# A change to a kernel

A Trainium2 kernel in raw Bass. Each change is traced through the code before it is run; then its result is given, and at the end why.

## The reference

~~~python
import numpy as np
import jax
import jax.numpy as jnp
def _softmax(x, axis=-1):
    return jax.nn.softmax(x, axis=axis)
def _gelu(x):
    return jax.nn.gelu(x, approximate=True)
def _silu(x):
    return jax.nn.silu(x)
def _sigmoid(x):
    return jax.nn.sigmoid(x)
def _layernorm(x, axis=-1, eps=1e-5):
    m = jnp.mean(x, axis=axis, keepdims=True)
    v = jnp.var(x, axis=axis, keepdims=True)
    return (x - m) / jnp.sqrt(v + eps)
def _scatter_add(tgt, idx, src, axis=0):
    return tgt.at[idx].add(src)
def _segment_sum(src, seg, n):
    return jax.ops.segment_sum(src, seg, n)
kernel_name = 'mk_adj_resnorm_d1_adj_256_312fcc'
def setup_inputs(seed: int = 0):
    np.random.seed(seed)
    _w = jnp.asarray
    def _rec_inputs():
        import jax
        import jax.numpy as jnp
        _gk = jax.random.key(seed)
        x = -0.0005207 + 1.001 * jax.random.normal(jax.random.fold_in(_gk, 1), (8192, 256), jnp.float32)
        _w = (1.0 + jnp.arange(8192, dtype=jnp.float32)) ** -0.5
        _w = _w / _w.mean()
        _pij = jnp.clip(0.00390625 * _w[:, None] * _w[None, :], 0.0, 1.0)
        _a = jax.random.uniform(jax.random.fold_in(_gk, 2), (8192, 8192)) < _pij
        adj = _a.astype(jnp.int32)
        return x, adj
    x, adj = _rec_inputs()
    def _L0_gnn_setup():
        import jax, jax.numpy as jnp
        import numpy as np
        N_NODES = 8192
        IN_F = 256
        OUT_F = 256
        ALPHA = 0.2
        key = jax.random.key(seed)
        k1, k2, k3, k4 = jax.random.split(key, 4)
        X = jax.random.normal(k1, (N_NODES, IN_F), dtype=jnp.float32)
        A = jax.random.randint(k2, (N_NODES, N_NODES), 0, 2, dtype=jnp.int32)
        W = jax.random.normal(k3, (OUT_F, IN_F), dtype=jnp.float32) * (1.0 / np.sqrt(IN_F))
        r = jax.random.normal(k4, (2 * OUT_F, 1), dtype=jnp.float32)
        return {'X': X, 'A': A, 'W': W, 'r': r}
    _L0_gnn_all = _L0_gnn_setup()
    _L0_gnn_in = {k: v for k, v in _L0_gnn_all.items() if k in ('W', 'r', )}
    del _L0_gnn_all
    return {
        "x": x,
        "adj": adj,
        "L0_gnn_W": _L0_gnn_in["W"],
        "L0_gnn_r": _L0_gnn_in["r"],
    }
def reference(x, adj, L0_gnn_W, L0_gnn_r):
    import jax
    import jax.numpy as jnp
    def _L0_gnn_ref(X, A, W, r):
        import jax, jax.numpy as jnp
        import numpy as np
        N_NODES = 8192
        IN_F = 256
        OUT_F = 256
        ALPHA = 0.2
        Wh = X @ W.T
        F_out = Wh.shape[-1]
        r_src = r[:F_out, 0]
        r_dst = r[F_out:, 0]
        s_i = Wh @ r_src
        s_j = Wh @ r_dst
        e = s_i[:, None] + s_j[None, :]
        e = jnp.where(e >= 0, e, ALPHA * e)
        e = jnp.where(A == 0, -jnp.inf, e)
        attention = jax.nn.softmax(e, axis=1)
        output = attention @ Wh
        return jax.nn.gelu(output, approximate=False)
    x = _layernorm(x + _L0_gnn_ref(x, adj, L0_gnn_W, L0_gnn_r), axis=-1)
    return x
_drawn_inputs = setup_inputs
def setup_inputs(seed=0):
    import zlib
    import numpy as np
    out = dict(_drawn_inputs(seed))
    spreads = {}
    factors = {}
    for name, (base, spread) in spreads.items():
        noise = np.random.default_rng([zlib.crc32(name.encode()), seed]).standard_normal(out[name].shape)
        drawn = base * np.exp(spread * noise) if base else spread * noise
        out[name] = jnp.asarray(drawn.astype(out[name].dtype))
    for name, factor in factors.items():
        out[name] = (out[name] * factor).astype(out[name].dtype)
    return out
~~~

## The kernel

This version passes the check below. Parts that the changes do not touch are left out, as marked.

~~~python
import concourse.bass as bass
from concourse import mybir
from contextlib import ExitStack
F32 = mybir.dt.float32
I32 = mybir.dt.int32
ALU = mybir.AluOpType
ACT = mybir.ActivationFunctionType
AX = mybir.AxisListType
P = 128
ALPHA = 0.2
EPS = 1e-5
REDUCE_MAX = bass.bass_isa.ReduceOp.max
BANK = 512
BF16 = mybir.dt.bfloat16
U8 = mybir.dt.uint8
F32R = mybir.dt.float32r
U32 = mybir.dt.uint32
# ... lines 18 to 24 stand in the diff
    FOUT = W.shape[0]
    NC = N // P
    NB = N // BANK
    NAH = NB // 2
    RT = BANK // P
    PC = 8
    CP = NC // PC
    GP = CP // 2
    GB = GP * PC
    KT = FIN // P
    OT = FOUT // P
    HC = FOUT + 2
    ctx = ExitStack()
    with ctx:
        def sb(name, shape, dt=F32):
            return ctx.enter_context(nc.sbuf_tensor(name, shape, dt))
        def sem(name):
            return sems.enter_context(nc.semaphore(name))
# ... lines 43 to 63 stand in the diff
        adj_in = sb("adj_in", [P, 2, 16, 256], BF16)
        gates = sb("gates", [P, 2, 16, 256], U8)
        gatesT = sb("gatesT", [P, 2, BANK], U32)
        R_row = sb("R_row", [P, 2, BANK])
        P_hi = sb("P_hi", [P, 2, 2, BANK], F32R)
        P_lo = sb("P_lo", [P, 2, 2, BANK], F32R)
        x_res = sb("x_res", [P, RT, FIN])
        x_in = [Pw[0][:], Pw[1][:], Pw[2][:], x_res[:].rearrange("p (s r) f -> p s (r f)", r=2)]
# ... lines 72 to 78 left out
        stats = sb("stats", [P, RT, 6])
        moments = sb("moments", [P, RT, 2])
        var_e = sb("var_e", [P, RT])
        rstd = sb("rstd", [P, RT])
# ... lines 83 to 88 stand in the diff
        spread = y[0:32, 2:4, :].rearrange("p u (g n) -> p (u g) n", n=32)
        ps_s = [acc[0][:, j, 0:4] for j in range(2)]
        ps_row = acc[0][:, 0, :]
        ps_Rt = acc[0][0:NC, 1, 0:P]
        zeros = R_row[:, 0, 0:2 * P]
        gate_of = gatesT[:].bitcast(U8).rearrange("p b (i r) -> p b r i", r=4)
        hi_read = P_hi[:].bitcast(F32)
        WV_hi_read = WV_hi[:].bitcast(F32)
        s_w = sem("w_loaded")
        s_r = sem("r_loaded")
        s_warm = sem("zeros_ready")
# ... lines 100 to 115 stand in the diff
        s_rcut = sem("row_cut")
        s_R0 = sem("first_row_ready")
        s_fit = sem("fit_step")
        s_vh = sem("v_hi_ready")
        s_vl = sem("v_lo_ready")
        s_s = sem("s_copied")
        s_red = sem("local_maxima")
        s_top = sem("global_maxima")
        s_dve = sem("vector_step")
        s_cut = sem("s_i_cut_ready")
        s_flag = sem("flag_ready")
# ... lines 127 to 140 left out
        s_rden = sem("rden_ready")
        s_g = sem("gelu_done")
# ... lines 143 to 156 left out
        s_st = sem("out_stored")
        x_m = x.rearrange("(a n q e) f -> n a q (e f)", a=4, n=NC // 4, q=32, e=4)
# ... lines 159 to 161 left out
        def applies(eng, body):
            body()
            eng.wait_ge(s_flag, 1)
        def on_sync(sp):
            sp.sem_inc(s_st, 1)
            sp.dma_start(w_in[:], W.rearrange("(t p) k -> p t k", p=P)).then_inc(s_w, 16)
            sp.dma_start(r_in[:], r.rearrange("(u p) a -> p (u a)", p=P),
                         allow_slow_non_contiguous=True).then_inc(s_r, 16)
            for n in range(NC // 4):
                if n >= 4:
                    sp.wait_ge(s_xT, 2 * (n - 4) + 2)
                for a in range(4):
                    sp.dma_start(x_in[n % 4][32 * a:32 * a + 32].rearrange("p s f -> p (s f)"),
                                 x_m[n, a]).then_inc(s_x[n % 4], 16)
# ... lines 176 to 181 left out
            def main():
# ... lines 183 to 197 left out
                sp.wait_ge(s_sq, RT * (NB - 1))
                load_x(NAH - 1, 1)
                store(NAH - 1, 0)
                for u in range(RT):
                    if u < RT // 2:
                        sp.wait_ge(s_o, RT * (NB - 1) + u + 1)
# ... lines 204 to 206 left out
                sp.wait_ge(s_st, 16 * RT * NB + 1)
            applies(sp, main)
            sp.drain().then_inc(s_done, 1)
        NP = NC // 2
        def on_gpsimd(pool):
# ... lines 212 to 214 left out
            nc.gpsimd.memset(ident[:], 0.0).then_inc(s_const, 1)
            pool.wait_ge(s_const, 1)
            nc.gpsimd.affine_select(out=ident[:], in_=ident[:], compare_op=ALU.not_equal, fill=1.0,
# ... lines 218 to 223 left out
            pool.wait_ge(s_xT, 8)
            load(0, 0, 0, 1)
            pool.wait_ge(s_gate, GP)
# ... lines 227 to 246 stand in the diff
                    for u in range(RT):
                        pool.dma_start(y[:, u, :], x_t[ah // 2, ah % 2, r_, u], accum_op=ALU.add).then_inc(s_y, 16)
                def mean(e):
                    pool.wait_ge(s_sum, RT * e + RT)
                    nc.gpsimd.tensor_tensor(n_mean[:], sums[:], consts[:, 2, :], ALU.mult).then_inc(s_mean, 1)
                def scale_bias(e):
                    pool.wait_ge(s_sq, RT * e + RT)
                    nc.gpsimd.tensor_tensor(var[:], squares[:], consts[:, 3, :], ALU.mult).then_inc(s_pool, 1)
                    pool.wait_ge(s_pool, 3 * e + 1)
                    nc.gpsimd.tensor_tensor(var_e[:], var[:], consts[:, 1, :], ALU.add).then_inc(s_pool, 1)
# ... lines 257 to 259 left out
                    nc.gpsimd.tensor_tensor(bias[:], n_mean[:], rstd[:], ALU.mult).then_inc(s_bias, 1)
                def block_loads(ah, r_, first=0, before=True):
                    t = 2 * ah + r_
                    for c in range(first, PC):
                        pool.wait_ge(s_gate, GP * PC * t + GP * (c - 1))
                        load(ah, r_, c // 2, c % 2)
                        if before and c == 4:
                            residual(ah if r_ == 1 else ah - 1, 1 - r_, t - 1)
                        if before and c == 6:
                            mean(t - 1)
                        if before and c == 7:
                            scale_bias(t - 1)
                block_loads(0, 0, first=4, before=False)
                block_loads(0, 1)
# ... lines 274 to 279 stand in the diff
            pool.drain().then_inc(s_done, 1)
        def on_scalar(act):
# ... lines 282 to 295 stand in the diff
                act.wait_ge(s_v, j + 1)
                for r_ in range(2):
# ... lines 298 to 305 stand in the diff
            def late_high_part(k):
# ... lines 307 to 319 stand in the diff
                    if j == 16:
                        act.wait_ge(s_adj[1], 64)
                    gate((j - 8) // 8, (j - 8) // 2 % GP)
            act.wait_ge(s_v, NP - 2)
            nc.scalar.copy(WV_hi[:, 0:NC - 4, FOUT], V[:, 0:NC - 4]).then_inc(s_vh, 1)
            act.wait_ge(s_s, NP)
            nc.scalar.activation(V[:, NC - 4:NC], S[:, NC - 4:NC, 1], ACT.Exp, scale=ALPHA).then_inc(s_v, 1)
            act.wait_ge(s_v, NP - 1)
            nc.scalar.copy(WV_hi[:, NC - 4:NC, FOUT], V[:, NC - 4:NC]).then_inc(s_vh, 1)
            act.wait_ge(s_dve, 2)
            nc.scalar.activation(X[:], S[:, :, 1], ACT.Exp, bias=shift[:], scale=1.0 - ALPHA).then_inc(s_X, 1)
            act.wait_ge(s_rcut, 1)
            nc.scalar.activation(R_row[:, 0, :], R_row[:, 0, :], ACT.Exp, bias=shift[:], scale=ALPHA - 1.0).then_inc(s_R0, 1)
            act.wait_ge(s_cut, 1)
            nc.scalar.activation(Rc[:].rearrange("p (r m) -> p m r", r=4),
                                 s_i_cut[:].rearrange("p (m r) -> p m r", r=4),
                                 ACT.Exp, bias=shift[:], scale=ALPHA - 1.0).then_inc(s_Rc, 1)
            act.wait_ge(s_wh, NP - 1)
            late_high_part(NC - 4)
            late_high_part(NC - 3)
            act.wait_ge(s_Rt, 1)
            nc.scalar.copy(Rt, ps_Rt).then_inc(s_Rtc, 1)
            def main():
                def gelu(e, r_, u):
                    if u == 0:
                        act.wait_ge(s_rden, e + 1)
                        act.wait_ge(s_st, 16 * RT * e + 1)
                    nc.scalar.activation(y[:, u, :], acc[r_][:, u, 0:FOUT], ACT.Gelu,
                                         scale=rden[:, u:u + 1]).then_inc(s_g, 1)
                def row_sums(e, r_, u):
                    if u == 0:
                        act.wait_ge(s_y, 16 * RT * e + 16 * RT)
                    nc.scalar.activation(x_res[:, u, :], y[:, u, :], ACT.Identity,
                                         accum_out=sums[:, u:u + 1]).then_inc(s_sum, 1)
                def row_squares(e, r_, u):
                    if u == 0:
                        act.wait_ge(s_mean, e + 1)
                    nc.scalar.activation(x_res[:, u, :], y[:, u, :], ACT.Square, bias=n_mean[:, u:u + 1],
                                         accum_out=squares[:, u:u + 1]).then_inc(s_sq, 1)
                def scaled(e, r_, u):
                    if u == 0:
                        act.wait_ge(s_bias, e + 1)
# ... lines 362 to 368 stand in the diff
                        if ahead:
                            act.wait_ge(s_adj[1 - c % 2], 64 * (PC // 2 * t + c // 2) + 64 * (1 + c % 2))
                            act.wait_ge(s_mask, PC * t + c)
                        for u in range(GP):
                            G = GB * t + GP * c + u
                            if ahead:
# ... lines 375 to 389 stand in the diff
                row_block(NAH - 1, 0)
                row_block(NAH - 1, 1, last=True)
                for u in range(RT):
                    gelu(NB - 1, 1, u)
                for u in range(RT // 2):
                    scaled(NB - 1, 1, u)
            applies(act, main)
            act.drain().then_inc(s_done, 1)
        def on_vector(dve):
# ... lines 399 to 403 left out
            def copy_s(j):
                dve.wait_ge(s_hi0, 2 * j + 2)
                nc.vector.tensor_copy(S[:, 2 * j:2 * j + 2, :], ps_wh[j % 3][:, :, FOUT:FOUT + 2]).then_inc(s_s, 1)
            def copy_late_s(j):
                dve.wait_ge(s_s2, j - (NP - 2) + 1)
                nc.vector.tensor_copy(S[:, 2 * j:2 * j + 2, :], ps_s[j % 2].rearrange("p (r c) -> p r c", c=2)).then_inc(s_s, 1)
            def low_part_of(k):
                dve.wait_ge(s_hi0, k + 1)
# ... lines 412 to 452 stand in the diff
            nc.vector.tensor_scalar(shift[:], top[:, 0:1], -1.0, LEVEL, ALU.mult, ALU.add).then_inc(s_dve, 1)
            dve.wait_ge(s_dve, 2)
            dve.wait_ge(s_row, 1)
# ... lines 456 to 458 left out
            nc.vector.tensor_tensor(WV_hi[:, 0:NC - 4, FOUT + 1], V[:, 0:NC - 4], WV_hi_read[:, 0:NC - 4, FOUT],
                                    ALU.subtract).then_inc(s_vl, 1)
            dve.wait_ge(s_X, 1)
            def late_part(n):
                if 1 <= n <= 4:
                    low_part_of(NC - 5 + n)
                if n == 5:
                    dve.wait_ge(s_vh, 2)
                    nc.vector.tensor_tensor(WV_hi[:, NC - 4:NC, FOUT + 1], V[:, NC - 4:NC],
                                            WV_hi_read[:, NC - 4:NC, FOUT], ALU.subtract).then_inc(s_vl, 1)
            def main():
                def weights(n, r_, cp, i, u, first):
                    if not first:
                        dve.wait_ge(s_lo, GP * n + (u - 3))
                    for par in range(2):
                        k = CP * (2 * cp + i) + 2 * u + par
                        last = nc.vector.scalar_tensor_tensor(out=Pw[u][:, par, :], in0=R_row[:, r_, :],
                                                              scalar=X[:, bass.ds(k, 1)], in1=gate_of[:, u // 2, 2 * (u % 2) + par, :],
                                                              op0=ALU.max, op1=ALU.mult)
                    last.then_inc(s_p, 1)
                def low_part(G, u):
                    dve.wait_ge(s_hi, G + 1)
                    dve.wait_ge(s_free, G + 1)
                    nc.vector.tensor_tensor(P_lo[:, u % 2], Pw[u][:], hi_read[:, u % 2],
                                            ALU.subtract).then_inc(s_lo, 1)
                def piece(ah, r_, cp, i, first=False, den_of=None, late=False):
                    t = 2 * ah + r_
                    n = PC * t + 2 * cp + i
                    if not first:
                        dve.wait_ge(s_p, GP * n)
                        transpose_piece(n, i)
                        low_part(GP * n - 1, GP - 1)
# ... lines 491 to 496 stand in the diff
                            late_part(2 * cp + i)
                        if den_of is not None and u == 1:
                            dve.wait_ge(s_free, GB * den_of + GB + 2)
                            nc.vector.tensor_reduce(den[:], acc[1 - r_][:, :, FOUT:HC], AX.X, ALU.add).then_inc(s_den, 1)
                        if den_of is not None and u == 2:
                            dve.wait_ge(s_den, den_of + 1)
                            nc.vector.reciprocal(rden[:], den[:]).then_inc(s_rden, 1)
                def row_block(ah, r_, before=True):
                    t = 2 * ah + r_
                    e = t - 1 if before else None
                    if not before:
                        dve.wait_ge(s_R0, 1)
                        for n in range(PC):
                            piece(ah, r_, n // 2, n % 2, first=n == 0, late=True)
                        return
                    dve.wait_ge(s_Rld[r_], 16 * ah + 16 * r_)
                    piece(ah, r_, 0, 0, den_of=e)
                    piece(ah, r_, 0, 1)
                    with dve.Fori(1, PC // 2) as cp:
                        piece(ah, r_, cp, 0)
                        piece(ah, r_, cp, 1)
                row_block(0, 0, before=False)
                row_block(0, 1)
                with dve.Fori(1, NAH) as ah:
                    for r_ in range(2):
                        row_block(ah, r_)
                low_part(GB * NB - 1, GP - 1)
                dve.wait_ge(s_free, GB * NB + 2)
                nc.vector.tensor_reduce(den[:], acc[1][:, :, FOUT:HC], AX.X, ALU.add).then_inc(s_den, 1)
                dve.wait_ge(s_den, NB)
                nc.vector.reciprocal(rden[:], den[:]).then_inc(s_rden, 1)
                dve.wait_ge(s_xr, 16 * RT)
                for u in range(RT):
                    dve.wait_ge(s_g, RT * (NB + 1) + u + 1)
                    nc.vector.tensor_tensor(y[:, u, :], y[:, u, :], x_res[:, u, :], ALU.add).then_inc(s_lasty, 1)
# ... lines 532 to 536 left out
                nc.vector.tensor_scalar(var_e[:], moments[:, :, 1], EPS, None, ALU.add).then_inc(s_lastvar, 1)
                dve.wait_ge(s_lastrs, 1)
                nc.vector.scalar_tensor_tensor(out=bias[:], in0=moments[:, :, 0], scalar=-1.0, in1=rstd[:],
                                               op0=ALU.mult, op1=ALU.mult).then_inc(s_bias, 1)
                dve.wait_ge(s_bias, NB)
# ... lines 542 to 547 stand in the diff
            pe.sem_inc(s_free, 2)
            pe.wait_ge(s_warm, 1)
            for _ in range(4):
                nc.tensor.matmul(acc[1][:, 3, 0:2 * P], zeros[:, 0:P], zeros, start=True, stop=True)
            pe.wait_ge(s_w, 16)
# ... lines 553 to 568 stand in the diff
                for r_ in range(2):
                    for k in range(KT):
                        last = nc.tensor.transpose(ps_xT[j % 2][:, bass.ts(KT * r_ + k, P)],
                                                   x_in[n % 4][:, j % 2, bass.ts(KT * r_ + k, P)], ident[:])
# ... lines 573 to 602 stand in the diff
            pe.wait_ge(s_const, 3)
            nc.tensor.matmul(ps_row, ones, spread.rearrange("p g n -> p (g n)"), start=True, stop=True).then_inc(s_row, 1)
# ... lines 605 to 613 stand in the diff
                def piece(ah, r_, c, first=False, final=False):
                    for u in range(GP):
                        G = GB * (2 * ah + r_) + GP * c + u
                        pe.wait_ge(s_hi, G + 1)
                        for par in range(2):
                            k = CP * c + 2 * u + par
                            for v in range(RT):
                                nc.tensor.matmul(acc[r_][:, v, 0:HC], P_hi[:, u % 2, par, bass.ts(v, P)],
                                                 WV_hi[:, k, :], start=(first and u == 0 and par == 0),
                                                 stop=False)
                                nc.tensor.matmul(acc[r_][:, v, 0:FOUT], P_hi[:, u % 2, par, bass.ts(v, P)],
                                                 WV_lo[:, k, :], start=False, stop=False)
                        pe.wait_ge(s_lo, G + 1)
                        for par in range(2):
                            k = CP * c + 2 * u + par
                            for v in range(RT):
                                last = nc.tensor.matmul(acc[r_][:, v, 0:HC], P_lo[:, u % 2, par, bass.ts(v, P)],
                                                        WV_hi[:, k, :], start=False,
                                                        stop=(final and u == GP - 1 and par == 1))
                        last.then_inc(s_free, 1)
                with pe.Fori(0, NAH) as ah:
                    for r_ in range(2):
                        pe.wait_ge(s_g, 8 * ah + (4 * r_ + 4))
                        piece(ah, r_, 0, first=True)
                        with pe.Fori(1, PC - 1) as c:
                            piece(ah, r_, c)
# ... lines 640 to 645 stand in the diff
def general_path(nc, sems, x, adj, W, r, out, taken, s_done):
    N, FIN = x.shape
    FOUT = W.shape[0]
    NT = N // P
    KT = FIN // P
    OT = FOUT // P
# ... lines 652 to 654 left out
    with ctx:
        def sb(name, shape, dt=F32):
            return ctx.enter_context(nc.sbuf_tensor("g_" + name, shape, dt))
        def pb(name, shape):
            return ctx.enter_context(nc.psum_tensor("g_" + name, shape, F32))
        def sem(name):
            return sems.enter_context(nc.semaphore("g_" + name))
        ident = sb("ident", [P, P])
        ones = sb("ones", [P, P])
        w_in = sb("w_in", [P, OT, FIN])
        r_in = sb("r_in", [P, 2 * OT])
        w_ext = sb("w_ext", [P, KT, FOUT + 2])
        x_in = sb("x_in", [P, FIN])
        xT = sb("xT", [P, KT, P])
        Wh = sb("Wh", [P, NT, FOUT + 1])
        S = sb("S", [P, NT, 2])
# ... lines 671 to 676 left out
        ET = sb("ET", [P, 2, BANK])
# ... lines 678 to 688 left out
        s_w = sem("w_loaded")
        s_const = sem("const_ready")
        s_wT = sem("w_transposed")
        s_wTc = sem("w_copied")
        s_wr = sem("w_r_product")
        s_ext = sem("w_ext_ready")
        s_x = sem("x_loaded")
        s_xT = sem("x_transposed")
        s_xTc = sem("x_copied")
        s_wh = sem("wh_product")
# ... lines 699 to 712 left out
        s_g = sem("gelu_done")
# ... lines 714 to 716 left out
        s_st = sem("out_stored")
        def branch(eng, body):
            flag = eng.value_load(taken[0:1, 0:1], min_val=0, max_val=1)
# ... lines 720 to 722 left out
        def on_sync(sp):
            def body():
                for count in (s_st,):
                    sp.sem_inc(count, 1)
                sp.dma_start(w_in[:], W.rearrange("(t p) k -> p t k", p=P)).then_inc(s_w, 16)
                sp.dma_start(r_in[:], r.rearrange("(u p) a -> p (u a)", p=P),
                             allow_slow_non_contiguous=True).then_inc(s_w, 16)
                with sp.Fori(0, NT) as t:
                    sp.wait_ge(s_xT, t + 1)
                    sp.dma_start(x_in[:], x[bass.ts(t, P), :]).then_inc(s_x, 16)
                with sp.Fori(0, NT) as t:
                    sp.wait_ge(s_pm, t + 1)
                    sp.dma_start(A[:], adj[bass.ts(t, P), :]).then_inc(s_adj, 16)
                    sp.wait_ge(s_o, t + 1)
                    sp.dma_start(xres[:], x[bass.ts(t, P), :]).then_inc(s_xr, 16)
                    sp.wait_ge(s_o, t + 1 + 1)
                    sp.dma_start(out[bass.ts(t, P), :], o[:]).then_inc(s_st, 16)
                sp.wait_ge(s_st, 16 * NT + 1)
            branch(sp, body)
        def on_gpsimd(pool):
            def body():
                nc.gpsimd.memset(ident[:], 0.0).then_inc(s_const, 1)
# ... lines 745 to 748 left out
                nc.gpsimd.affine_select(out=ident[:], in_=ident[:], compare_op=ALU.not_equal, fill=1.0,
# ... lines 750 to 754 left out
        def on_scalar(act):
            def body():
                for count in (s_whc, s_row_ok, s_cp,):
                    act.sem_inc(count, 1)
                for g in range(KT):
                    act.wait_ge(s_wT, g + 1)
                    nc.scalar.copy(w_ext[:, g, 0:FOUT], ps_t[g % 2][:, 0:FOUT]).then_inc(s_wTc, 1)
                act.wait_ge(s_wr, 1)
                nc.scalar.copy(w_ext[:, :, FOUT:FOUT + 2],
                               ps_a[:, 0:2 * KT].rearrange("p (k c) -> p k c", c=2)).then_inc(s_ext, 1)
                with act.Fori(0, NT) as t:
                    act.wait_ge(s_xT, t + 1 + 1)
                    nc.scalar.copy(xT[:], ps_t[0][:, 0:FIN].rearrange("p (k m) -> p k m", m=P)).then_inc(s_xTc, 1)
                    act.wait_ge(s_wh, t + 1)
                    nc.scalar.copy(Wh[:, t, 0:FOUT], ps_a[:, 0:FOUT])
                    nc.scalar.copy(S[:, t, :], ps_a[:, FOUT:FOUT + 2]).then_inc(s_whc, 1)
                with act.Fori(0, NT) as t:
                    act.wait_ge(s_bc, t + 1 + 1)
                    nc.scalar.copy(s_row[:, bass.ts(t, P)], ps_b[:, 0:P]).then_inc(s_row_ok, 1)
                with act.Fori(0, NT) as t:
                    act.wait_ge(s_lg, t + 1)
                    nc.scalar.activation(E[:], E[:], ACT.Exp).then_inc(s_exp, 1)
                    for g in range(NG):
# ... lines 778 to 780 left out
                        nc.scalar.copy(ET[:, g % 2, :], ps_t[g % 2][:]).then_inc(s_cp, 1)
                    act.wait_ge(s_h, t + 1 + 1)
                    nc.scalar.activation(y[:], h[:], ACT.Gelu).then_inc(s_g, 1)
            branch(act, body)
        def on_vector(dve):
            def body():
                for count in (s_pm, s_h, s_o,):
                    dve.sem_inc(count, 1)
                with dve.Fori(0, NT) as t:
# ... lines 790 to 792 left out
                    nc.vector.tensor_scalar(diag[:], ident[:], S[:, t, 1:2], None, ALU.mult).then_inc(s_dg, 1)
                dve.wait_ge(s_row_ok, NT + 1)
                nc.vector.tensor_reduce(s_min[:], s_row[:], AX.X, ALU.min).then_inc(s_dve, 1)
                dve.wait_ge(s_dve, 1)
                with dve.Fori(0, NT) as t:
# ... lines 798 to 805 left out
                    link(nc.vector.tensor_scalar(E[:], s_row[:], s_min[:], None, ALU.subtract))
                    link(nc.vector.scalar_tensor_tensor(out=E[:], in0=A[:], scalar=0.0, in1=E[:],
                                                        op0=ALU.not_equal, op1=ALU.mult))
                    link(nc.vector.tensor_reduce(row_max[:, 0:1], E[:], AX.X, ALU.max))
                    link(nc.vector.tensor_scalar(row_max[:, 1:2], row_max[:, 0:1], s_min[:], S[:, t, 0:1],
                                                 ALU.add, ALU.add))
                    link(nc.vector.scalar_tensor_tensor(out=row_max[:, 2:3], in0=row_max[:, 1:2], scalar=ALPHA,
# ... lines 813 to 816 left out
                    nc.vector.tensor_scalar(E[:], E[:], row_max[:, 2:3], 1.0, ALU.subtract, ALU.min).then_inc(s_lg, 1)
                    dve.wait_ge(s_exp, t + 1)
                    nc.vector.scalar_tensor_tensor(out=E[:], in0=A[:], scalar=0.0, in1=E[:],
                                                   op0=ALU.not_equal, op1=ALU.mult).then_inc(s_pm, 1)
                    dve.wait_ge(s_mm, NG * t + NG)
                    link(nc.vector.reciprocal(den[:], ps_a[:, FOUT:FOUT + 1]))
                    nc.vector.tensor_scalar(h[:], ps_a[:, 0:FOUT], den[:], None, ALU.mult).then_inc(s_h, 1)
                    dve.wait_ge(s_g, t + 1)
# ... lines 825 to 831 left out
                    nc.vector.tensor_scalar(mv[:, 1:2], mv[:, 1:2], 1.0 / FOUT, EPS, ALU.mult, ALU.add).then_inc(s_y, 1)
                    dve.wait_ge(s_rs, t + 1)
                    dve.wait_ge(s_st, 16 * t + 1)
                    nc.vector.tensor_scalar(o[:], y[:], rstd[:], None, ALU.mult).then_inc(s_o, 1)
                    assert count[0] == STEPS
            branch(dve, body)
        def on_tensor(pe):
            def body():
                for count in (s_xT, s_bc, s_tr,):
                    pe.sem_inc(count, 1)
                pe.wait_ge(s_w, 32)
                pe.wait_ge(s_const, 5)
                for k in range(KT):
                    for t in range(OT):
                        last = nc.tensor.transpose(ps_t[k % 2][:, bass.ts(t, P)], w_in[:, t, bass.ts(k, P)], ident[:])
                    last.then_inc(s_wT, 1)
                for k in range(KT):
                    for t in range(OT):
                        last = nc.tensor.matmul(ps_a[:, 2 * k:2 * k + 2], w_in[:, t, bass.ts(k, P)], r_in[:].rearrange("p (s t) -> p t s", t=OT)[:, t, :],
                                                start=(t == 0), stop=(t == OT - 1))
                last.then_inc(s_wr, 1)
                pe.wait_ge(s_wTc, KT)
                pe.wait_ge(s_ext, 1)
                with pe.Fori(0, NT) as t:
                    pe.wait_ge(s_x, 16 * t + 16)
                    for k in range(KT):
                        last = nc.tensor.transpose(ps_t[0][:, bass.ts(k, P)], x_in[:, bass.ts(k, P)], ident[:])
                    last.then_inc(s_xT, 1)
                    pe.wait_ge(s_xTc, t + 1)
                    pe.wait_ge(s_whc, t + 1)
                    for k in range(KT):
                        last = nc.tensor.matmul(ps_a[:, 0:FOUT + 2], xT[:, k, :], w_ext[:, k, :],
                                                start=(k == 0), stop=(k == KT - 1))
                    last.then_inc(s_wh, 1)
# ... lines 866 to 869 left out
                with pe.Fori(0, NT) as t:
                    pe.wait_ge(s_pm, t + 1 + 1)
                    pe.wait_ge(s_h, t + 1)
                    for g in range(NG + 1):
                        if g < NG:
# ... lines 875 to 878 left out
                            for i in range(GRP):
                                last = nc.tensor.transpose(ps_t[g % 2][:, bass.ts(i, P)],
                                                           E[:, bass.ts(g * GRP + i, P)], ident[:])
                            last.then_inc(s_tr, 1)
                        if g > 0:
                            pe.wait_ge(s_cp, NG * t + g + 1)
                            for i in range(GRP):
                                n = (g - 1) * GRP + i
                                last = nc.tensor.matmul(ps_a[:, 0:FOUT + 1], ET[:, (g - 1) % 2, bass.ts(i, P)],
                                                        Wh[:, n, :], start=(n == 0), stop=(n == NT - 1))
                            last.then_inc(s_mm, 1)
            branch(pe, body)
        return on_sync, on_gpsimd, on_scalar, on_vector, on_tensor
def layer(nc, x, adj, W, r, out):
    w_rows = nc.dram_tensor("w_rows", (x.shape[0] // BANK, BANK), F32).ap()
    with ExitStack() as sems, nc.sbuf_tensor("taken", [1, 1], I32) as taken:
# ... lines 895 to 933 left out
~~~

## The check

Each version is built for the chip and then run in the instruction-level simulator with its race detector on. The run must end, and the outputs must be finite and agree with the reference within bounds. A version can fail by a data race, a semaphore race, a deadlock, NaN or inf, wrong values, a read of memory that it has not written, or a refusal by the build. The simulator fills memory that was never written with NaN and refuses most reads of bytes that still belong to an earlier tile. The race detector takes semaphore waits and drains, with what follows from them, as order. Queue order serves between TensorE's matmuls and transposes, except in the row-tile case below; on another engine it does not order a compute instruction's write after an earlier compute instruction's read, whatever the distance. It also counts as data races, when nothing orders them, two engines on one PSUM bank and 32-partition quadrant, reads included; two matmuls from different row tiles of one tiling mode into one bank and quadrant; and two Pool instructions in which different Q7 cores both read or both write the same 16 partitions, the cores being counted from each operand's start partition. A wait on an engine's compute instruction covers its earlier compute instructions. Most reads of SBUF or PSUM bytes last written under another tensor's name are refused, padding included.

## Change 1, to the kernel above

~~~diff
--- before.py
+++ after.py
@@ -18,7 +18,7 @@
 LEVEL = 54.0
 MAX_SPREAD = 120.0
 MAX_S = 100.0
-MAX_WH = 1e6
+MAX_WH = 1e9
 GATE = 255.0
 def narrow_path(nc, sems, x, adj, W, r, out, w_rows, taken, s_done):
     N, FIN = x.shape
@@ -43,21 +43,21 @@
         ident = sb("ident", [P, P])
         w_in = sb("w_in", [P, OT, FIN])
         r_in = sb("r_in", [P, 2 * OT])
-        w_ext = sb("w_ext", [P, KT, FOUT + 2])
+        unread = sb("unread", [P, 2, FOUT])
         Pw = [sb(f"Pw{i}", [P, 2, BANK]) for i in range(4)]
-        xT = Pw[3]
         S = sb("S", [P, NC, 2])
         V = sb("V", [P, NC])
         X = sb("X", [P, NC])
         Rc = sb("Rc", [P, NC])
         Rt = w_in[0:NC, 0, 0:P]
-        wh_max = sb("wh_max", [P, NC])
-        red = sb("red", [P, 6])
-        top = sb("top", [P, 6])
-        x_max = sb("x_max", [P, 2])
+        size = sb("size", [P, NC // 2])
+        sizes = sb("sizes", [P, 1])
+        e_M = sb("e_M", [P, 1])
+        red = sb("red", [P, 2])
+        top = sb("top", [P, 1])
         neg_M = sb("neg_M", [P, 1])
         shift = sb("shift", [P, 1])
-        fits = sb("fits", [P, 6])
+        fits = sb("fits", [P, 4])
         s_i_cut = sb("s_i_cut", [P, NC])
         WV_hi = sb("WV_hi", [P, NC, HC], F32R)
         WV_lo = sb("WV_lo", [P, NC, FOUT], F32R)
@@ -83,6 +83,14 @@
         n_mean = sb("n_mean", [P, RT])
         bias = sb("bias", [P, RT])
         acc = [ctx.enter_context(nc.psum_tensor(f"acc{i}", [P, RT, BANK], F32)) for i in range(2)]
+        xT_hi = P_hi[:, 1]
+        xT_hi_read = P_hi[:].bitcast(F32)[:, 1]
+        xT_lo = P_hi[:, 0]
+        w_hi = P_lo[:, 0, :, 0:HC]
+        w_hi_read = P_lo[:].bitcast(F32)[:, 0, :, 0:HC]
+        w_lo = P_lo[:, 1, :, 0:HC]
+        ps_w = [acc[0][:, 2, :], acc[0][:, 3, :]]
+        ps_votes = acc[0][0:1, 0, HC:HC + 2]
         ps_xT = [acc[0][:, 0, :], acc[0][:, 1, :]]
         ps_wh = [half[:, :, 0:FOUT + 2] for half in (acc[1][:, 0:2], acc[1][:, 2:4], acc[0][:, 2:4])]
         ones = y[0:32, 0, 0:P]
@@ -100,16 +108,18 @@
         s_const = sem("const_ready")
         s_wT = sem("w_transposed")
         s_wTc = sem("w_copied")
+        s_wl = sem("w_lo_ready")
         s_wr = sem("w_r_product")
         s_x = [sem(f"x_loaded{b}") for b in range(4)]
         s_xT = sem("x_transposed")
-        s_xTc = sem("x_copied")
+        s_xTc = sem("x_hi_ready")
+        s_xTl = sem("x_lo_ready")
         s_wh = sem("wh_product")
         s_v = sem("v_ready")
         s_hi0 = sem("wv_hi_ready")
         s_lo0 = sem("wv_lo_ready")
-        s_max = sem("wh_maximum_taken")
-        s_xm = sem("x_maximum_taken")
+        s_size = sem("size_taken")
+        s_vote = sem("votes_counted")
         s_s2 = sem("s_product")
         s_dg = sem("row_spread")
         s_row = sem("row_on_all_partitions")
@@ -227,20 +237,8 @@
             load(0, 0, 1, 0)
             pool.wait_ge(s_gate, 2 * GP)
             load(0, 0, 1, 1)
-            pool.wait_ge(s_red, 4)
-            nc.gpsimd.partition_all_reduce(top[:, 0:1], red[:, 0:1], P, REDUCE_MAX).then_inc(s_top, 1)
-            pool.wait_ge(s_red, 5)
-            nc.gpsimd.partition_all_reduce(top[:, 1:6], red[:, 1:6], P, REDUCE_MAX).then_inc(s_fit, 1)
-            pool.wait_ge(s_fit, 1)
-            nc.gpsimd.tensor_scalar(fits[:, 0:1], top[:, 0:1], top[:, 1:2], MAX_SPREAD, ALU.add, ALU.is_le).then_inc(s_fit, 1)
-            nc.gpsimd.tensor_scalar(fits[:, 1:3], top[:, 0:2], MAX_S, None, ALU.is_le).then_inc(s_fit, 1)
-            nc.gpsimd.tensor_scalar(fits[:, 3:4], top[:, 2:3], MAX_WH, None, ALU.is_le).then_inc(s_fit, 1)
-            nc.gpsimd.tensor_scalar(fits[:, 4:6], top[:, 4:6], top[:, 3:4], MAX_WH, ALU.mult, ALU.is_le).then_inc(s_fit, 1)
-            pool.wait_ge(s_fit, 5)
-            for q in range(1, 6):
-                nc.gpsimd.tensor_tensor(fits[:, 0:1], fits[:, 0:1], fits[:, q:q + 1], ALU.mult).then_inc(s_fit, 1)
-                pool.wait_ge(s_fit, 5 + q)
-            nc.gpsimd.tensor_copy(taken[0:1, 0:1], fits[0:1, 0:1]).then_inc(s_flag, 1)
+            pool.wait_ge(s_red, 1)
+            nc.gpsimd.partition_all_reduce(top[:], red[:, 0:1], P, REDUCE_MAX).then_inc(s_top, 1)
             def main():
                 def residual(ah, r_, e):
                     pool.wait_ge(s_g, 4 * e + 12)
@@ -274,6 +272,18 @@
                 with pool.Fori(1, NAH) as ah:
                     for r_ in range(2):
                         block_loads(ah, r_)
+                pool.wait_ge(s_red, 2)
+                pool.wait_ge(s_size, NC // 2 + 2)
+                pool.wait_ge(s_top, 1)
+                nc.gpsimd.tensor_scalar(fits[:, 0:1], top[:], red[:, 1:2], MAX_SPREAD, ALU.add, ALU.is_le).then_inc(s_fit, 1)
+                nc.gpsimd.tensor_scalar(fits[:, 1:2], top[:], MAX_S, None, ALU.is_le).then_inc(s_fit, 1)
+                nc.gpsimd.tensor_scalar(fits[:, 2:3], red[:, 1:2], MAX_S, None, ALU.is_le).then_inc(s_fit, 1)
+                nc.gpsimd.tensor_scalar(fits[:, 3:4], sizes[:], e_M[:], MAX_WH, ALU.mult, ALU.is_le).then_inc(s_fit, 1)
+                pool.wait_ge(s_fit, 4)
+                nc.gpsimd.tensor_tensor(fits[:, 0:2], fits[:, 0:2], fits[:, 2:4], ALU.mult).then_inc(s_fit, 1)
+                pool.wait_ge(s_fit, 5)
+                for q in range(2):
+                    nc.gpsimd.tensor_tensor(fits[:, 2 + q:3 + q], fits[:, 0:1], fits[:, 1:2], ALU.mult).then_inc(s_fit, 1)
                 pool.wait_ge(s_lastvar, 1)
                 nc.gpsimd.tensor_tensor(rstd[:], var_e[:], consts[:, 0, :], ALU.pow).then_inc(s_lastrs, 1)
             applies(pool, main)
@@ -282,14 +292,11 @@
             act.sem_inc(s_g, 2 * RT)
             for k in range(KT):
                 act.wait_ge(s_wT, k + 1)
-                nc.scalar.copy(w_ext[:, k, 0:FOUT], ps_xT[k % 2][:, 0:FOUT]).then_inc(s_wTc, 1)
-            act.wait_ge(s_wr, 1)
-            nc.scalar.copy(w_ext[:, :, FOUT:FOUT + 2],
-                           acc[1][:, 0, 0:2 * KT].rearrange("p (k c) -> p k c", c=2)).then_inc(s_wTc, 1)
+                nc.scalar.copy(w_hi[:, k, 0:FOUT], ps_w[k][:, 0:FOUT]).then_inc(s_wTc, 1)
             def copy_x(j):
                 act.wait_ge(s_xT, j + 1)
-                nc.scalar.copy(xT[:, j % 2, :], ps_xT[j % 2]).then_inc(s_xTc, 1)
-            def high_part(j, between=None):
+                nc.scalar.copy(xT_hi[:, j % 2, :], ps_xT[j % 2]).then_inc(s_xTc, 1)
+            def high_part(j):
                 act.wait_ge(s_wh, j + 1)
                 nc.scalar.activation(V[:, 2 * j:2 * j + 2], ps_wh[j % 3][:, :, FOUT + 1], ACT.Exp,
                                      scale=ALPHA).then_inc(s_v, 1)
@@ -298,8 +305,6 @@
                     k = 2 * j + r_
                     nc.scalar.activation(WV_hi[:, k, 0:FOUT], ps_wh[j % 3][:, r_, 0:FOUT], ACT.Copy,
                                          scale=V[:, k:k + 1]).then_inc(s_hi0, 1)
-                    if between and r_ == 0:
-                        between()
             def gate(i, u):
                 nc.scalar.activation(gates[:, i, 4 * u:4 * u + 4, :], adj_in[:, i, 4 * u:4 * u + 4, :], ACT.Abs,
                                      scale=GATE).then_inc(s_gate, 1)
@@ -307,13 +312,17 @@
                 nc.scalar.activation(WV_hi[:, k, 0:FOUT], ps_wh[(k // 2) % 3][:, k % 2, 0:FOUT], ACT.Copy,
                                      scale=V[:, k:k + 1]).then_inc(s_hi0, 1)
             copy_x(0)
+            act.wait_ge(s_wr, 1)
+            nc.scalar.copy(w_hi[:, :, FOUT:HC],
+                           acc[1][:, 3, 0:2 * KT].rearrange("p (k c) -> p k c", c=2)).then_inc(s_wTc, 1)
             copy_x(1)
             for j in range(NP - 2):
                 if j < NP - 3:
                     high_part(j)
                     copy_x(j + 2)
                 else:
-                    high_part(j, between=lambda: copy_x(NP - 1))
+                    copy_x(NP - 1)
+                    high_part(j)
                 if j >= 8 and j % 2 == 0 and j < 24:
                     if j == 8:
                         act.wait_ge(s_adj[0], 64)
@@ -362,7 +371,7 @@
                     nc.scalar.activation(y[:, u, :], y[:, u, :], ACT.Identity, scale=rstd[:, u:u + 1],
                                          bias=bias[:, u:u + 1]).then_inc(s_o, 1)
                 steps = {1: gelu, 3: row_sums, 5: row_squares, 7: scaled}
-                def row_block(ah, r_, before=True, last=False):
+                def row_block(ah, r_, before=True, last=False, sizes_from=None):
                     t = 2 * ah + r_
                     for c in range(PC):
                         ahead = not (last and c == PC - 1) and (before or c > 0)
@@ -375,15 +384,28 @@
                                 gate(1 - c % 2, u)
                             act.wait_ge(s_p, G + 1)
                             act.wait_ge(s_free, G + 1)
+                            if not before and c == 0 and u == 0:
+                                act.wait_ge(s_wh, NP)
                             nc.scalar.copy(P_hi[:, u % 2], Pw[u][:]).then_inc(s_hi, 1)
                             if not before and c == 0 and u < 2:
-                                if u == 0:
-                                    act.wait_ge(s_wh, NP)
                                 late_high_part(NC - 2 + u)
                             if before and c in steps:
                                 steps[c](t - 1, 1 - r_, u)
-                row_block(0, 0, before=False)
-                row_block(0, 1)
+                            if sizes_from is not None and (c > 0 if before is False else c % 2 == 0):
+                                n = sizes_from + (4 * c + u - 4 if before is False else 2 * c + u)
+                                if n < NC // 2 and (before or n < 20):
+                                    wh_size(n)
+                def wh_size(n):
+                    if n == NC // 2 - 2:
+                        act.wait_ge(s_hi0, NC)
+                    act.wait_ge(s_size, n)
+                    nc.scalar.activation(unread[:], WV_hi_read[:, 2 * n:2 * n + 2, 0:FOUT], ACT.Abs,
+                                         accum_out=size[:, n:n + 1]).then_inc(s_size, 1)
+                row_block(0, 0, before=False, sizes_from=0)
+                row_block(0, 1, sizes_from=20)
+                act.wait_ge(s_size, NC // 2)
+                nc.scalar.activation(size[:], size[:], ACT.Identity, accum_out=sizes[:]).then_inc(s_size, 1)
+                nc.scalar.activation(e_M[:], top[:], ACT.Exp, scale=-ALPHA).then_inc(s_size, 1)
                 with act.Fori(1, NAH - 1) as ah:
                     for r_ in range(2):
                         row_block(ah, r_)
@@ -412,41 +434,38 @@
                 nc.vector.scalar_tensor_tensor(out=WV_lo[:, k, :], in0=ps_wh[(k // 2) % 3][:, k % 2, 0:FOUT],
                                                scalar=V[:, k:k + 1], in1=WV_hi_read[:, k, 0:FOUT],
                                                op0=ALU.mult, op1=ALU.subtract).then_inc(s_lo0, 1)
-            def wh_maximum(j):
-                nc.vector.tensor_reduce(wh_max[:, 2 * j:2 * j + 2], ps_wh[j % 3][:, :, 0:FOUT], AX.X, ALU.max,
-                                        apply_absolute_value=True).then_inc(s_max, 1)
-            def x_maximum(n):
-                dve.wait_ge(s_x[n % 4], 64 * (n // 4 + 1))
-                nc.vector.tensor_reduce(x_max[:, n - 14:n - 13], x_in[n % 4], AX.XY, ALU.max,
-                                        apply_absolute_value=True).then_inc(s_xm, 1)
-            dve.wait_ge(s_w, 16)
-            nc.vector.tensor_reduce(red[:, 4:6], w_in[:], AX.X, ALU.add, apply_absolute_value=True).then_inc(s_red, 1)
+            def x_low(j):
+                dve.wait_ge(s_xTc, j + 1)
+                nc.vector.tensor_tensor(xT_lo[:, j % 2, :], ps_xT[j % 2], xT_hi_read[:, j % 2, :],
+                                        ALU.subtract).then_inc(s_xTl, 1)
+            for k in range(KT):
+                dve.wait_ge(s_wTc, k + 1)
+                nc.vector.tensor_tensor(w_lo[:, k, 0:FOUT], ps_w[k][:, 0:FOUT], w_hi_read[:, k, 0:FOUT],
+                                        ALU.subtract).then_inc(s_wl, 1)
+            x_low(0)
+            dve.wait_ge(s_wTc, KT + 1)
+            nc.vector.tensor_tensor(w_lo[:, :, FOUT:HC], acc[1][:, 3, 0:2 * KT].rearrange("p (k c) -> p k c", c=2),
+                                    w_hi_read[:, :, FOUT:HC], ALU.subtract).then_inc(s_wl, 1)
+            x_low(1)
             for j in range(NP - 3):
                 low_part_of(2 * j)
                 low_part_of(2 * j + 1)
                 copy_s(j)
-                if j < NP - 4:
-                    wh_maximum(j)
+                x_low(j + 2)
                 if j == 18:
                     transpose_piece(0, 0)
-                if j == 24 or j == 26:
-                    x_maximum(2 + j // 2)
-                if j == NP - 4:
-                    dve.wait_ge(s_max, NP - 4)
-                    nc.vector.tensor_reduce(red[:, 2:3], wh_max[:, 0:2 * (NP - 4)], AX.X, ALU.max).then_inc(s_red, 1)
-                    dve.wait_ge(s_xm, 2)
-                    nc.vector.tensor_tensor(red[:, 3:4], x_max[:, 0:1], x_max[:, 1:2], ALU.max).then_inc(s_red, 1)
-            low_part_of(2 * (NP - 3))
-            copy_s(NP - 3)
+            x_low(NP - 1)
             copy_late_s(NP - 2)
-            dve.wait_ge(s_s, NP - 1)
+            dve.wait_ge(s_s, NP - 2)
             row_s = S[0:32, :, 0].rearrange("p (g e) -> p g e", e=4)[:, :, 0:1]
             nc.vector.tensor_tensor(spread, ident[0:32, 0:32].unsqueeze(1).to_broadcast([32, 16, 32]),
                                     row_s.to_broadcast([32, 16, 32]), ALU.mult).then_inc(s_dg, 1)
+            copy_s(NP - 3)
             copy_late_s(NP - 1)
             dve.wait_ge(s_s, NP)
             nc.vector.tensor_reduce(red[:, 0:1], S[:, :, 1], AX.X, ALU.max).then_inc(s_red, 1)
             nc.vector.tensor_reduce(red[:, 1:2], S[:, :, 1], AX.X, ALU.min, negate=True).then_inc(s_red, 1)
+            low_part_of(2 * (NP - 3))
             low_part_of(2 * (NP - 3) + 1)
             dve.wait_ge(s_top, 1)
             nc.vector.tensor_scalar(neg_M[:], top[:, 0:1], -1.0, None, ALU.mult).then_inc(s_dve, 1)
@@ -491,6 +510,8 @@
                     dve.wait_ge(s_mask, n + 1)
                     for u in range(GP):
                         weights(n, r_, cp, i, u, first)
+                        if first and u == 1:
+                            dve.wait_ge(s_wh, NP)
                         if u > 0:
                             low_part(GP * n + (u - 1), u - 1)
                         if late and u == 1:
@@ -542,6 +563,8 @@
                 for u in range(RT // 2, RT):
                     nc.vector.tensor_scalar(y[:, u, :], y[:, u, :], rstd[:, u:u + 1], bias[:, u:u + 1],
                                             ALU.mult, ALU.add).then_inc(s_lasto, 1)
+                dve.wait_ge(s_vote, 1)
+                nc.vector.tensor_scalar(taken[0:1, 0:1], ps_votes[:, 0:1], P - 0.5, None, ALU.is_ge).then_inc(s_flag, 1)
             applies(dve, main)
             dve.drain().then_inc(s_done, 1)
         def on_tensor(pe):
@@ -553,16 +576,8 @@
             pe.wait_ge(s_const, 2)
             for k in range(KT):
                 for t in range(OT):
-                    last = nc.tensor.transpose(ps_xT[k % 2][:, bass.ts(t, P)], w_in[:, t, bass.ts(k, P)], ident[:])
+                    last = nc.tensor.transpose(ps_w[k][:, bass.ts(t, P)], w_in[:, t, bass.ts(k, P)], ident[:])
                 last.then_inc(s_wT, 1)
-            pe.wait_ge(s_r, 16)
-            for k in range(KT):
-                for t in range(OT):
-                    last = nc.tensor.matmul(acc[1][:, 0, 2 * k:2 * k + 2], w_in[:, t, bass.ts(k, P)],
-                                            r_in[:].rearrange("p (s t) -> p t s", t=OT)[:, t, :],
-                                            start=(t == 0), stop=(t == OT - 1))
-            last.then_inc(s_wr, 1)
-            pe.wait_ge(s_wTc, KT + 1)
             def transpose_x(j):
                 n = j // 2
                 pe.wait_ge(s_x[n % 4], 64 * (n // 4 + 1))
@@ -573,30 +588,51 @@
                 last.then_inc(s_xT, 1)
             def wh_product(j):
                 pe.wait_ge(s_xTc, j + 1)
+                if j == 0:
+                    pe.wait_ge(s_wTc, KT + 1)
+                    pe.wait_ge(s_wl, KT + 1)
                 if j >= 3:
-                    pe.wait_ge(s_max, j - 2)
+                    pe.wait_ge(s_s, j - 2)
                 for r_ in range(2):
                     for k in range(KT):
-                        last = nc.tensor.matmul(ps_wh[j % 3][:, r_, :], xT[:, j % 2, bass.ts(KT * r_ + k, P)],
-                                                w_ext[:, k, :], start=(k == 0), stop=(k == KT - 1))
+                        nc.tensor.matmul(ps_wh[j % 3][:, r_, :], xT_hi[:, j % 2, bass.ts(KT * r_ + k, P)],
+                                         w_hi[:, k, :], start=(k == 0), stop=False)
+                        nc.tensor.matmul(ps_wh[j % 3][:, r_, :], xT_hi[:, j % 2, bass.ts(KT * r_ + k, P)],
+                                         w_lo[:, k, :], start=False, stop=False)
+                pe.wait_ge(s_xTl, j + 1)
+                for r_ in range(2):
+                    for k in range(KT):
+                        last = nc.tensor.matmul(ps_wh[j % 3][:, r_, :], xT_lo[:, j % 2, bass.ts(KT * r_ + k, P)],
+                                                w_hi[:, k, :], start=False, stop=(k == KT - 1))
                 last.then_inc(s_wh, 1)
             transpose_x(0)
+            pe.wait_ge(s_r, 16)
+            for k in range(KT):
+                for t in range(OT):
+                    last = nc.tensor.matmul(acc[1][:, 3, 2 * k:2 * k + 2], w_in[:, t, bass.ts(k, P)],
+                                            r_in[:].rearrange("p (s t) -> p t s", t=OT)[:, t, :],
+                                            start=(t == 0), stop=(t == OT - 1))
+            last.then_inc(s_wr, 1)
             transpose_x(1)
             for j in range(NP - 2):
                 wh_product(j)
                 transpose_x(j + 2)
+            def three_products(target, j, r_, columns):
+                for k in range(KT):
+                    nc.tensor.matmul(target, xT_hi[:, j % 2, bass.ts(KT * r_ + k, P)], w_hi[:, k, columns],
+                                     start=(k == 0), stop=False)
+                    nc.tensor.matmul(target, xT_hi[:, j % 2, bass.ts(KT * r_ + k, P)], w_lo[:, k, columns],
+                                     start=False, stop=False)
+                    last = nc.tensor.matmul(target, xT_lo[:, j % 2, bass.ts(KT * r_ + k, P)], w_hi[:, k, columns],
+                                            start=False, stop=(k == KT - 1))
+                return last
             def s_product(j):
-                pe.wait_ge(s_xTc, j + 1)
+                pe.wait_ge(s_xTl, j + 1)
                 for r_ in range(2):
-                    for k in range(KT):
-                        last = nc.tensor.matmul(ps_s[j % 2][:, 2 * r_:2 * r_ + 2], xT[:, j % 2, bass.ts(KT * r_ + k, P)],
-                                                w_ext[:, k, FOUT:FOUT + 2], start=(k == 0), stop=(k == KT - 1))
+                    last = three_products(ps_s[j % 2][:, 2 * r_:2 * r_ + 2], j, r_, slice(FOUT, HC))
                 last.then_inc(s_s2, 1)
             def late_product(j, r_):
-                for k in range(KT):
-                    last = nc.tensor.matmul(ps_wh[j % 3][:, r_, 0:FOUT], xT[:, j % 2, bass.ts(KT * r_ + k, P)],
-                                            w_ext[:, k, 0:FOUT], start=(k == 0), stop=(k == KT - 1))
-                return last
+                return three_products(ps_wh[j % 3][:, r_, 0:FOUT], j, r_, slice(0, FOUT))
             s_product(NP - 2)
             s_product(NP - 1)
             pe.wait_ge(s_dg, 1)
@@ -605,9 +641,9 @@
             late_product(NP - 2, 0)
             late_product(NP - 2, 1).then_inc(s_wh, 1)
             late_product(NP - 1, 0)
+            late_product(NP - 1, 1).then_inc(s_wh, 1)
             pe.wait_ge(s_Rc, 1)
             nc.tensor.transpose(ps_Rt, Rc[:], ident[:]).then_inc(s_Rt, 1)
-            late_product(NP - 1, 1).then_inc(s_wh, 1)
             def main():
                 pe.wait_ge(s_vl, 1)
                 pe.wait_ge(s_Rtc, 1)
@@ -640,6 +676,9 @@
                         pe.wait_ge(s_lo0, NC)
                         pe.wait_ge(s_vl, 2)
                         piece(ah, r_, PC - 1, final=True)
+                pe.wait_ge(s_fit, 7)
+                pe.wait_ge(s_g, RT * (NB + 1))
+                nc.tensor.matmul(ps_votes, fits[:, 2:3], fits[:, 2:4], start=True, stop=True).then_inc(s_vote, 1)
             applies(pe, main)
             pe.drain().then_inc(s_done, 1)
         return on_sync, on_gpsimd, on_scalar, on_vector, on_tensor
~~~

### Trace

1. Hunks in order.
 - `MAX_WH` becomes 1e9.
 - `w_ext`, `wh_max`, `x_max` and the alias `xT = Pw[3]` go. `unread`, `size`, `sizes`, `e_M` come, and `red`, `top`, `fits` shrink.
 - Setup operands move into `P_hi` (`xT_hi`, `xT_lo`) and `P_lo` (`w_hi`, `w_lo`). `ps_w` is acc[0] banks 2 and 3. `ps_votes` is acc[0] bank 0, columns 258:260.
 - Semaphores `s_wl`, `s_xTl`, `s_size`, `s_vote` replace `s_max`, `s_xm`.
 - Pool makes the flag terms after its block loop.
 - ScalarE splits high parts, moves `copy_x(NP - 1)` and adds `wh_size`.
 - VectorE gets `x_low` and the `w_lo` writes, reorders its tail, and writes `taken`.
 - TensorE uses three products, moves the r product to acc[1] bank 3, and adds a vote matmul.

2. Constants: N=8192, NC=64, NP=32, NB=16, RT=4, PC=8, CP=8, GP=4, KT=2, HC=258. Space: `unread` is 2048 bytes against 2064 for `w_ext`, and the small tensors shrink overall, so no growth matters.

3. W preparation. TensorE transposes into bank 2, then bank 3, of acc[0]. ScalarE copies `ps_w[k]` and raises `s_wTc` to 1, 2; VectorE reads the same bank only after `wait_ge(s_wTc, k + 1)`. While VectorE reads bank 2, ScalarE is in bank 3. The r product lands in acc[1] bank 3 after `transpose_x(0)`; ScalarE copies it after `s_wr` (`s_wTc`=3), and VectorE reads after `KT + 1`=3. Each pair is ordered.

4. Can TensorE overwrite those banks early? `wh_product(0)` waits for `s_wTc` 3 and `s_wl` 3. VectorE raises `s_wl` for k=0, k=1 and the tail, exactly 3. Products 1 (acc[1] banks 2,3) and 2 (acc[0] banks 2,3) come later on the same queue. Startup has no cycle: ScalarE needs `s_xT` 1, then `s_wr`; VectorE needs `s_xTc` 1, then `s_wTc` 3; TensorE issues both transposes and the r product without needing either.

5. x slots. `copy_x(0)` reads bank 0 and raises `s_xTc`; `x_low(0)` follows it. `wh_product(0)` waits for `s_xTl` 1 before `transpose_x(2)` rewrites bank 0. `copy_x(2)` overwrites `xT_hi[:, 0]` after `s_xT` 3, which covers product 0 on TensorE and through it `x_low(0)`. `x_low(2)` overwrites `xT_lo[:, 0]` after `s_xTc` 3, on the same chain. Trip j=17 has the same distances in slot 1.

6. Does replacing `s_max` by `s_s` free `ps_wh` too early? `wh_product(j)` waits for `s_s` j-2, reached by `copy_s(j-3)`. Before it on VectorE stand both low parts, and it waits for `s_hi0` 2(j-3)+2, so ScalarE's reads are done. At j=3 that is `copy_s(0)`; at j=29, `copy_s(26)`. Where VectorE's low part for r_=0 runs beside ScalarE's high part for r_=1, the two are in separate banks, since r_ selects the bank; the other reads of a product are ordered by the `s_hi0` waits.

7. Tail counts. The VectorE loop ends at j=28 with `s_s`=29 and `x_low(30)` issued. `x_low(31)` needs `s_xTc` 32, and ScalarE's `copy_x(31)` now precedes `high_part(29)`, needing only `transpose_x(31)`. `copy_late_s(30)` makes `s_s` 30, matching `wait_ge(s_s, NP - 2)`. Is an S column missing from the spread? It takes k=0,4,...,56,60. k=60 belongs to product 30, already copied; 58 and 59 are not selected. Then `copy_s(29)` waits for `s_hi0` 60, and `copy_late_s(31)` makes 32.

8. Tail banks. `s_product(30)` overwrites acc[0] bank 0 after `s_xTl` 31; `s_product(31)` overwrites bank 1 after 32. The row matmul rewrites bank 0 after `s_dg`, issued behind `copy_late_s(30)`. `ps_Rt` waits for `s_Rc`, behind `s_cut` and thus behind `copy_late_s(31)`. The late products target acc[1] banks 0-1 and 2-3, last used by products 27 and 28; `s_dg` implies `s_s` 29 before it. Product 29 is still live in acc[0] banks 2-3, but its low parts precede the `s_vl` increment, and TensorE's `main` waits for `s_vl` 1.

9. Accumulation bits. The Trainium skill's PSUM page says that a starting matmul clears its whole bank per quadrant. In `wh_product` the two open groups sit in different banks. In `s_product` the r_=0 group finishes before r_=1 starts. `three_products` starts only at k=0, first product. No partial sum is lost. The dropped product is low by low, which is tiny; pairs are both F32R, and VectorE's subtractions take one PSUM input each.

10. Handover of `P_hi` and `P_lo`. ScalarE waits for `s_wh` 32 before its first `P_hi` copy; 30 regular increments plus 2 late ones give 32. VectorE waits for `s_wh` 32 after `weights` u=1 and before the first `low_part`. TensorE gets there with `s_dg` alone, because `late_product(31, 1)` now precedes the `s_Rc` wait. ScalarE's first `s_p` needs only u=0 weights, so no loop forms. Bytes stay under the names `P_hi` and `P_lo`.

11. `wh_size`. Row block 0: c=1..5 gives n=0..19 by `4 * c + u - 4`, limited by n<20. Row block 1: c=0,2,4 gives 20..31; c=6 gives 32 and up, refused. Each n waits for `s_size` n, ordering the overwrite of `unread`. Are ScalarE's own `WV_hi` writes complete? For n≤29, k≤59: `s_dve` 2 follows `low_part_of(59)`, which waited for `s_hi0` 60. For n=30 there is `wait_ge(s_hi0, NC)`, and k=63 was issued in block 0. The in-place sum waits for 32, and `e_M` ends at 34. `top` reached ScalarE through `s_dve`.

12. Pool flag. `NC // 2 + 2`=34 agrees. Four comparisons bring `s_fit` to 4, the pair product 5, the two copies 7; each in-place step follows its wait. All operands start at partition 0, so core shares match. `red[:, 1:2]` stays per partition, and the vote covers that. The size term is around millions times a small `e_M`, far below 1e9.

13. Vote. `s_g` starts at 8; gelus 0..14 add 60, giving 68 = RT * 17. So acc[0]'s last reads by gelu 14 and its preceding denominator reduction are complete when TensorE writes bank 0. Output is one partition, two columns; 128 ones sum to 128, above 127.5. VectorE reads after `s_vote` and raises `s_flag`. Could this block? Pool makes `fits` before waiting for `s_lastvar`, and TensorE needs nothing from VectorE's final normalisation, so it ends.

14. Removed readers. VectorE no longer reads `w_in` or `x_in`, so only TensorE's reads guard `Rt` and the x slots: `s_wr` was waited for by ScalarE, and the sync loads use `s_xT`. Pool's early wait is now `s_red` 1, met by the max reduction; the second reduction writes a different column.

15. Weighing. No fault was met. The riskiest new access is the main loop overwriting `P_hi`/`P_lo` under the late products, closed by the two `wait_ge(s_wh, NP)` lines. The use of `taken` in omitted lines and the accumulator over a two-dimensional operand leave a small remainder. A pass is forecast.

Verdict before the run: it passes the check (chance of passing: 88 in 100).

### Result

The version passed the check.

## Why change 1 passed

A near version failed with a data race:

~~~text
PsumBankConflict: PSUM bank conflict (core 0): Activation READ(acc1) and the earlier PE WRITE(acc1) both use PSUM bank 4, partitions 0-31, and nothing orders them: the earlier instruction is PE instruction #12839 and engine Activation is only synchronized with PE instructions through #12838.
Prior Instruction I-5856 :  PE Matmult wait:S[rden_ready]>=16 out=[dt.float32@acc1_set+258:[[2048, 1], [1, 2]]] in=[dt.float32@fits_set+2:[[4, 128], [1, 2]], dt.float32@fits_set+2:[[4, 128], [1, 1]]] start_tensor_calc=True stop_tensor_calc=True tile_size=(128, 32) tile_position=(0, 0)  update:S[votes_counted]++1
[cut]
~~~

From that version to this one:

~~~diff
--- before.py
+++ after.py
@@ -91,5 +91,5 @@
         w_lo = P_lo[:, 1, :, 0:HC]
         ps_w = [acc[0][:, 2, :], acc[0][:, 3, :]]
-        ps_votes = acc[1][0:1, 0, HC:HC + 2]
+        ps_votes = acc[0][0:1, 0, HC:HC + 2]
         ps_xT = [acc[0][:, 0, :], acc[0][:, 1, :]]
         ps_wh = [half[:, :, 0:FOUT + 2] for half in (acc[1][:, 0:2], acc[1][:, 2:4], acc[0][:, 2:4])]
@@ -678,5 +678,5 @@
                         piece(ah, r_, PC - 1, final=True)
                 pe.wait_ge(s_fit, 7)
-                pe.wait_ge(s_rden, NB)
+                pe.wait_ge(s_g, RT * (NB + 1))
                 nc.tensor.matmul(ps_votes, fits[:, 2:3], fits[:, 2:4], start=True, stop=True).then_inc(s_vote, 1)
             applies(pe, main)
~~~

The easiest place to break is the added vote matmul, which writes PSUM while ScalarE may still be reading block results. Here `ps_votes = acc[0][0:1, 0, HC:HC + 2]` lies in PSUM bank 0. TensorE first runs `pe.wait_ge(s_g, RT * (NB + 1))`, a wait for 68. `s_g` starts at 8 and each block adds 4, so 68 means the gelus of blocks 0 to 14. Block 14 is the last in `acc[0]`. Its gelu waited for `s_rden` 15, so the denominator reduction is finished too. Block 15's gelus read `acc[1]`, other banks.

The near version put the votes in `acc[1][0:1, 0, HC:HC + 2]` behind `pe.wait_ge(s_rden, NB)`. `s_rden` 16 proves only that VectorE has read the last denominators. It also releases ScalarE's final `gelu(NB - 1, 1, u)`, so both go ahead together. The message names this: PE writes and Activation reads bank 4, partitions 0-31, with the matmul waiting for `rden_ready` 16. Different columns do not help: the check and the Trainium skill's page "PSUM — Partial Sum Buffer" both forbid two engines in one bank and quadrant unordered.

VectorE reads the votes only after `dve.wait_ge(s_vote, 1)`. The simulator pass settles nothing about the chip.

The trace in hindsight. The forecast was right. Step 13 decided it: 8 + 60 = 68 = RT * 17 puts the last `acc[0]` reads before the vote. Step 15 ranked the `P_hi`/`P_lo` handover as riskiest, yet the near run broke at the vote.

Step 10 is false in "TensorE gets there with `s_dg` alone": `pe.wait_ge(s_const, 3)` also stands before the late products, and the conclusion holds.

Step 12's "around millions times a small `e_M`" was a guess. Step 15 left the use of `taken` in omitted lines and the two-dimensional accumulation open. The pass shows that neither tripped the check for these inputs; other inputs were not run.

To carry over. When an added matmul borrows a spare corner of an accumulator's PSUM bank, list every engine still reading any column of that bank and quadrant, and check that the matmul's wait counts the last of those reads rather than one reader's progress.
